# A change to a kernel

A Trainium2 kernel in raw Bass. Each change is traced through the code before it is run; then its result is given, and at the end why.

## The inputs

From the reference program:

~~~python
kernel_name = 'mk_flamingo_gated_d2_seqx_r4_4aa9a5'
~~~

The reference program's inputs, by name, type and shape:

~~~text
x: float32 [16, 256, 256]
ctx_768: float32 [16, 256, 192]
mask_BxS2_bk0: bool [16, 256]
g_xattn: float32 [2]
g_ffn: float32 [2]
L0_xattn_ln_x_g: float32 [192]
L0_xattn_ln_x_b: float32 [192]
L0_xattn_ln_l_g: float32 [256]
L0_xattn_ln_l_b: float32 [256]
L0_xattn_qn_g: float32 [64]
L0_xattn_kn_g: float32 [64]
L0_xattn_Wq: float32 [256, 256]
L0_xattn_Wkv: float32 [512, 192]
L0_xattn_Wlkv: float32 [512, 256]
L0_xattn_Wo: float32 [256, 256]
L0_xattn_bo: float32 [256]
L0_ffn_Wg: float32 [8, 256]
L0_ffn_W1: float32 [8, 352, 256]
L0_ffn_W2: float32 [8, 352, 256]
L0_ffn_W3: float32 [8, 256, 352]
L0_ffn_Ws1: float32 [352, 256]
L0_ffn_Ws2: float32 [352, 256]
L0_ffn_Ws3: float32 [256, 352]
L1_xattn_Wq: float32 [256, 256]
L1_xattn_bq: float32 [256]
L1_xattn_Wk: float32 [192, 256]
L1_xattn_bk: float32 [256]
L1_xattn_Wv: float32 [192, 256]
L1_xattn_bv: float32 [256]
L1_ffn_w_red: float32 [256, 16]
L1_ffn_wg: float32 [8, 16]
L1_ffn_W1: float32 [8, 256, 512]
L1_ffn_b1: float32 [8, 512]
L1_ffn_W2: float32 [8, 512, 256]
L1_ffn_b2: float32 [8, 256]
~~~

## The kernel

This version passes the check below. Parts that the changes do not touch are left out, as marked.

~~~python
import numpy as np
import concourse.bass as bass
from concourse import mybir
from contextlib import ExitStack
F32 = mybir.dt.float32
F16 = mybir.dt.float16
I32 = mybir.dt.int32
U8 = mybir.dt.uint8
ALU = mybir.AluOpType
ACT = mybir.ActivationFunctionType
AX = mybir.AxisListType
ds = bass.ds
P = 128
B, S, C = 16, 256, 256
DC = 192
H, D = 4, 64
T = S // P
KC = C // P
# ... lines 19 to 21 left out
CTX_CHUNKS = [(0, P), (P, DC - P)]
# ... lines 23 to 29 left out
WSCALE = 64.0
# ... lines 31 to 108 left out
def phase_constants(nc, a, g):
    with ExitStack() as c:
        sem = lambda n: phase_semaphore(nc, g, n)
# ... lines 112 to 147 left out
class Weights:
    def __init__(self, nc, g, a, c, layer):
# ... lines 150 to 161 left out
        sem = lambda n: phase_semaphore(nc, g, f"w{layer}_{n}")
# ... lines 163 to 183 left out
        act.sem_inc(self.g["carried_a"], 1)
# ... lines 185 to 192 left out
def count(value):
    return max(value, 0) if isinstance(value, int) else value
def within(i, n):
    return not isinstance(i, int) or 0 <= i < n
def over_batches(eng, first, step, last=B - 3, peeled=4):
    for n in range(first, peeled):
        step(n, n % 2)
    end = peeled + (last + 1 - peeled) // 2 * 2
    with eng.Fori(peeled, end - 1, 2) as n:
        step(n, 0)
        step(n + 1, 1)
    for n in range(end, B + 2):
        step(n, n % 2)
class Route:
    def __init__(self, nc, g, c, tag, K, SL, PR, RUN, rows, wg):
        self.nc, self.g, self.K, self.SL, self.PR, self.RUN, self.rows, self.wg = nc, g, K, SL, PR, RUN, rows, wg
        sb = lambda n, s, d=F32: c.enter_context(nc.sbuf_tensor(f"{tag}_{n}", s, d))
        sem = lambda n: phase_semaphore(nc, g, f"{tag}_{n}")
# ... lines 211 to 221 left out
        self.ex = sb("exps", [P, T, E + 1])
# ... lines 223 to 244 left out
        self.step = sem("route_step")
# ... lines 246 to 249 left out
    def pool_rstd(self, pool, n):
# ... lines 251 to 255 left out
        pool.sem_inc(self.rstd_ready, 1)
    def vector_stats(self, v, n, x):
        ch = Chain(v, self.stat_step, n * T)
        v.sem_inc(self.g["carried_v"], 1)
# ... lines 260 to 262 left out
        v.sem_inc(self.g["carried_v"], 1)
# ... lines 264 to 280 left out
    def act_cols(self, act, n, bank):
        act.wait_ge(self.logits_ready, count(n))
        act.wait_ge(self.z_turned, n + 1)
        act.activation(self.zT[:], bank, ACT.Copy).then_inc(self.cols_ready, 1)
# ... lines 285 to 290 left out
    def pe_prefix(self, pe, n, bank):
# ... lines 292 to 297 left out
        pe.matmul(bank[:, 2, :], g["ones"][:], self.A[:, 1, :], start=False, stop=True).then_inc(self.prefix_ready, 1)
    def act_exp(self, act, n):
        act.wait_ge(self.shifted_ready, n + 1)
        act.activation(self.ex[:], self.d[:], ACT.Exp).then_inc(self.exp_ready, 1)
    def vector_choose(self, v, n, p, logits, beside=None):
# ... lines 303 to 325 left out
        v.sem_inc(self.assigned_ready, 1)
# ... lines 327 to 329 left out
        v.sem_inc(self.shifted_ready, 1)
        assert ch.n == self.chosen_steps, ch.n
    def vector_slots(self, v, n, p, prefix):
# ... lines 333 to 353 left out
        v.sem_inc(self.idx_ready, 1)
        assert ch.n == self.steps, ch.n
    def act_tokens(self, act, n, p):
        act.wait_ge(self.scattered[p], count((n - p) * (8 * T)))
        act.wait_ge(self.stats_ready, n + 1)
        act.sem_inc(self.g["carried_a"], 1)
        act.activation(self.z[p][:, :, TOKEN:TOKEN + C], self.g["XR"][:, ds(n * T, T), :], ACT.Copy).then_inc(self.tokens_copied, 1)
    def pool_scatter(self, pool, n, p):
# ... lines 362 to 364 left out
        pool.sem_inc(self.g["carried"], 1)
# ... lines 366 to 374 left out
class Table:
    def __init__(self, nc, g, c, layer, space):
# ... lines 377 to 380 left out
        sem = lambda n: phase_semaphore(nc, g, f"t{layer}_{n}")
# ... lines 382 to 389 left out
        self.after, self.part, self.more = take(self.routed, E1), take(self.routed, E1), take(E, NT)
        self.tiota, self.tf, self.jiota, self.jf = take(tiles, dt=I32), take(tiles), take(NT, dt=I32), take(NT)
        self.cnt, self.nt, self.before, self.base, self.steps = take(E), take(E), take(E1), take(E1), take(E1)
        self.row, self.ex, self.runi = take(tiles), take(tiles), take(E, dt=I32)
        self.iotas, self.numbered, self.step, self.run_ready, self.padded = (sem(x) for x in ("iotas", "numbered", "step", "run_ready", "padded"))
# ... lines 395 to 404 left out
    def vector_table(self, v):
        RUN, g, tiles, routed, E1, dummy = self.RUN, self.g, self.tiles, self.routed, self.E1, self.dummy
        tf, jf, cnt, more, nt, before, base, steps = self.tf, self.jf, self.cnt, self.more, self.nt, self.before, self.base, self.steps
        after, part, row, ex = self.after, self.part, self.row, self.ex
# ... lines 409 to 411 left out
        v.sem_inc(self.run_ready, 1)
# ... lines 413 to 441 left out
def phase_attn0(nc, a, g):
    NS1 = DC - P
    with ExitStack() as c:
        sb = lambda n, s, d=F32: c.enter_context(nc.sbuf_tensor(f"a0_{n}", s, d))
        pb = lambda n: c.enter_context(nc.psum_tensor(f"a0_{n}", [P, 512], F32))
        sem = lambda n: phase_semaphore(nc, g, f"a0_{n}")
        halves = lambda n, shape: [sb(f"{n}_{x}", shape, F16) for x in ("high", "low")]
        wqs, wos, wls, wcs = halves("wq", [P, KC, C]), halves("wo", [P, KC, C]), halves("wlkv", [P, KC, 2 * C]), halves("wkv", [P, 2, 2 * C])
        PASSES = ((0, 0), (0, 1), (1, 0))
# ... lines 451 to 453 left out
        gains, gmax, gneg = sb("gain_rows", [P, 2, D]), sb("gain_bound", [P, 1]), sb("gain_products", [P, D])
        masku, maskf, bias = sb("mask_bytes", [P, B * T], U8), sb("mask_bias", [P, B, T]), sb("latent_bias", [P, 1])
# ... lines 456 to 459 left out
        lT, cT = sb("lat_cols", [P, KC, S]), sb("ctx_cols", [P, 2, S])
        lTs, cTs = halves("lat_cols", [P, KC, S]), halves("ctx_cols", [P, 2, S])
        qs, sq = sb("q_tokens", [P, T * H, D]), sb("q_squares", [P, T * H, D])
# ... lines 463 to 466 left out
        rr = [sb(f"k_scales{p}", [P, 16]) for p in range(2)]
        qTs = [halves(f"q_cols{p}", [P, 2, S]) for p in range(2)]
        kT = sb("k_cols", [P, 2, 2 * S])
        kTs = [halves(f"k_cols{p}", [P, 2, 2 * S]) for p in range(2)]
        va = [sb(f"v_ones{p}", [P, 4, H, D + 1]) for p in range(2)]
        pm = [sb(f"probs{i}", [P, 4, S]) for i in range(2)]
# ... lines 473 to 478 left out
        wl, wc = (x[:].rearrange("p j s -> p (j s)").rearrange("p (k c) -> p k c", k=KC) for x in pm)
        RB = [pb("front0"), pb("front1")]
        TA, TB = pb("tail_cols"), pb("tail_rows")
        SC = [pb("scores0"), pb("scores1")]
        O = [pb("out0"), pb("out1")]
        rt = Route(nc, g, c, "r0", 2, g["SL0"], g["PR0"], g["RUN0"], g["z0"], wg)
        weights, table, dummies_padded = Weights(nc, g, a, c, 0), Table(nc, g, c, 0, [x[:].rearrange("p j s -> p (j s)") for x in (pm[0], pm[1], ksq)]), sem("dummies_padded")
        consts_in, consts_ready, const_step = sem("consts_in"), sem("consts_ready"), sem("const_step")
        landed = [sem(f"landed{p}") for p in range(2)]
        s1_stats, s1_rstd, s1_norm, s1_turned, s1_cols = (sem(f"s1_{x}") for x in ("stats", "rstd", "norm", "turned", "cols"))
        proj_ready, freed_act, freed_dve = sem("proj_ready"), sem("proj_freed_act"), sem("proj_freed_dve")
        s1_ksq, s1_ssq, s1_ssk, s1_ss, s1_rq, s1_rr = (sem(f"s1_{x}") for x in ("ksq", "ssq", "ssk", "ss", "rq", "rr"))
        KSUM = TA[:, 0:16]
        s1_qn, s1_qturned, s1_qT = (sem(f"s1_{x}") for x in ("qn", "qturned", "qT"))
        scores, exps, pv = sem("scores"), sem("exps"), sem("pv")
        s2_on, s2_turned, s2_cols, s2_wo = (sem(f"s2_{x}") for x in ("on", "turned", "cols", "wo"))
        w_high, w_low, s1_high, s1_low, k_low, q_low, o_low = (sem(x) for x in ("w_high", "w_low", "s1_high", "s1_low", "k_low", "q_low", "o_low"))
        split = [(wq[:], [x[:] for x in wqs]), (wc[:, 0, :], [x[:, 0, :] for x in wcs]), (wc[0:NS1, 1, :], [x[0:NS1, 1, :] for x in wcs]),
                 (wl[:], [x[:] for x in wls]), (wo[:], [x[:] for x in wos])]
        d0, d1, d2, p1 = sem("dve_step0"), sem("dve_step1"), sem("dve_step2"), sem("pool_step1")
        D0, D1, D2, P1 = 4, 4, 4, 7
        loads = [(cols[:], a["cols0"]), (wq[:], a["wq0"].rearrange("(k p) f -> p k f", p=P)), (wo[:], a["wo0"].rearrange("(k p) f -> p k f", p=P)),
# ... lines 501 to 504 left out
                 (gains[:].rearrange("p k d -> p (k d)"), a["gains"].rearrange("(o n) -> o n", o=1).to_broadcast([P, 2 * D])),
                 (masku[:], a["mask"])]
        n_consts = 16 * len(loads)
        with nc.Block() as block:
            @block.sync
            def _(sp):
# ... lines 511 to 518 left out
                def step(n, q):
                    if within(n + 3, B):
                        load(n + 3, 1 - q)
                    if isinstance(n, int) and n == 2:
                        pad_dummies(sp, g, g["z0"], DUMMY0, dummies_padded)
                    if isinstance(n, int) and n == -3:
# ... lines 525 to 530 left out
                over_batches(sp, -3, step, B - 4)
# ... lines 532 to 536 left out
            def _(pool):
                def rstd(m):
# ... lines 539 to 547 left out
                    pool.sem_inc(s1_rstd, 1)
                    assert ch.n == P1, ch.n
                def squares(m, p):
                    pool.wait_ge(s1_ssk, count(m))
                    for i in range(2):
                        pool.wait_ge(freed_act, 3 * m + 2 + i)
                        ins = pool.tensor_tensor(ksq[:, i, :], kT[:, i, :], kT[:, i, :], ALU.mult)
                    ins.then_inc(s1_ksq, 1)
# ... lines 556 to 559 left out
                def k_scales(m, p):
                    pool.wait_ge(exps, count(16 * (m - 1)))
                    pool.wait_ge(s1_ss, m + 1)
                    pool.tensor_tensor(rr[p][:], ss[:, 8:24], g["mhalf"][:, 0:16], ALU.pow).then_inc(s1_rr, 1)
                def step(n, q):
                    if within(n + 2, B):
                        rstd(n + 2)
                    if within(n - 1, B):
                        rt.pool_rstd(pool, n - 1)
                    if within(n + 1, B):
                        squares(n + 1, 1 - q)
# ... lines 571 to 577 stand in the diff
                over_batches(pool, -2, step)
            @block.scalar
            def _(act):
# ... lines 581 to 627 stand in the diff
                    act.activation(onTs[0][:].rearrange("p k s -> p (k s)"), TA[:], ACT.Copy).then_inc(s2_cols, 1)
# ... lines 629 to 658 stand in the diff
                def split_weights():
                    for i, (w, halved) in enumerate(split):
                        v.wait_ge(w_high, i + 1)
                        v.scalar_tensor_tensor(halved[1], w, WSCALE, halved[0], ALU.mult, ALU.subtract).then_inc(w_low, 1)
                def constants():
                    v.wait_ge(consts_in, n_consts)
                    ch = Chain(v, const_step)
                    ch.link(v.tensor_scalar(gate64[:], g["gate"][:, 0:1], 1.0 / WSCALE, None, ALU.mult))
                    ch.link(v.scalar_tensor_tensor(gqk[:], gqk[:], D ** -0.5, knraw[:], ALU.mult, ALU.mult))
                    ch.link(v.tensor_tensor(gneg[:], gains[:, 0, :], gains[:, 1, :], ALU.mult))
                    ch.link(v.tensor_reduce(gmax[:], gneg[:], AX.X, ALU.max, apply_absolute_value=True))
                    ch.link(v.tensor_scalar(bias[:], gmax[:], -(D ** 0.5), None, ALU.mult))
                    ch.link(v.tensor_copy(maskf[:].rearrange("p b t -> p (b t)"), masku[:]))
                    ch.link(v.tensor_scalar(maskf[:], maskf[:], BIG, -BIG, ALU.mult, ALU.add))
                    ch.link(v.tensor_scalar(maskf[:], maskf[:], bias[:, 0:1], None, ALU.add))
                    ch.link(v.tensor_scalar(bo[:], bo[:], g["gate"][:, 0:1], None, ALU.mult))
                    for p in range(2):
                        ch.mark(v.memset(va[p][:, :, :, D:D + 1], 1.0))
                    ch.wait()
                    v.sem_inc(consts_ready, 3)
                chains = {}
                def pre_stats(m, p):
                    ch = chains["front"] = Chain(v, d0, m * D0)
# ... lines 682 to 687 left out
                    v.sem_inc(g["carried_v"], 1)
# ... lines 689 to 691 left out
                def pre_norm(m, p):
                    v.wait_ge(s1_turned, count(2 * m))
                    v.wait_ge(s1_rstd, m + 1)
                    x = XRTile(g["XR"], m)
                    for t in range(T):
# ... lines 697 to 705 stand in the diff
                    ins.then_inc(s1_low, 1)
                def front_k_low(m, p):
                    for i in range(2):
                        v.wait_ge(freed_act, 3 * m + 2 + i)
                        v.tensor_tensor(kTs[p][1][:, i, :], kT[:, i, :], kTs[p][0][:, i, :], ALU.subtract).then_inc(k_low, 1)
                def front_q_low(m, p):
                    v.wait_ge(s1_qT, m + 1)
                    v.scalar_tensor_tensor(qTs[p][1][:].rearrange("p k s -> p (k s)"), RB[1][:], gqk[:, 0:1],
                                           qTs[p][0][:].rearrange("p k s -> p (k s)"), ALU.mult, ALU.subtract).then_inc(q_low, 1)
# ... lines 715 to 717 left out
                def front_squares(m, p):
                    ch = chains["front1"] = Chain(v, d1, m * D1)
                    v.wait_ge(freed_act, 3 * m + 1)
# ... lines 721 to 723 left out
                    ch.mark(v.tensor_scalar(ss[:, 0:8], ss[:, 0:8], 1.0 / D, 1e-16, ALU.mult, ALU.max))
                    ch.wait()
                    v.sem_inc(s1_ssq, 1)
                def front_v(m, p, i):
                    v.tensor_scalar(va[p][:, 2 * i:2 * i + 2, :, 0:D].rearrange("p j h d -> p (j h) d"),
                                    RB[1 - i][:].rearrange("p (x d) -> p x d", d=D), 1.0 / WSCALE, None, ALU.mult).then_inc(freed_dve, 1)
                def front_sums(m):
                    ch = chains["front1"]
                    v.wait_ge(s1_rr, count(m))
                    ch.link(v.tensor_scalar(ss[:, 8:24], KSUM, 1.0 / D, 1e-16, ALU.mult, ALU.max))
                    v.sem_inc(s1_ss, 1)
                    assert ch.n == D1, ch.n
                def front_qn(m):
                    v.wait_ge(s1_qturned, count(m))
                    v.wait_ge(s1_rq, m + 1)
                    v.tensor_tensor(qn[:].rearrange("p t (h d) -> p (t h) d", d=D), qs[:], rq[:].unsqueeze(2).to_broadcast([P, 8, D]),
# ... lines 740 to 746 stand in the diff
                    ch.wait()
                    v.wait_ge(s2_turned, count(m))
                    for t in range(T):
                        ins = v.tensor_tensor(on[:, t, :].rearrange("p (h d) -> p h d", h=H), ov[t][:, :, 0:D],
                                              rs[:, t, :].unsqueeze(2).to_broadcast([P, H, D]), ALU.mult)
# ... lines 752 to 760 left out
                def step(n, q):
                    front, tail = within(n + 1, B), within(n - 1, B)
                    m = n - 1
                    if isinstance(n, int) and n == -1:
# ... lines 765 to 780 stand in the diff
                        tail_x1(m)
                    if within(n + 2, B):
                        pre_norm(n + 2, q)
                    if tail:
                        rt.vector_z(v, m, 1 - q, XRTile(g["XR"], m), True)
                    if front:
                        front_squares(n + 1, 1 - q)
                        front_k_low(n + 1, 1 - q)
                    if within(n + 1, weights.parts):
                        weights.low(v, n + 1, 1 - q)
# ... lines 791 to 797 stand in the diff
                        v.wait_ge(s1_ssk, n + 2)
                        front_v(n + 1, 1 - q, 1)
                        front_sums(n + 1)
                        front_q_low(n + 1, 1 - q)
                over_batches(v, -2, step)
                table.vector_table(v)
            @block.tensor
# ... lines 805 to 823 stand in the diff
                            for x, w in PASSES:
# ... lines 825 to 843 stand in the diff
                        for k, (o, r) in enumerate(CTX_CHUNKS):
                            for x, w in PASSES:
                                ins = pe.matmul(RB[1][:, t * C:(t + 1) * C], cTs[x][0:r, k, t * P:(t + 1) * P], wcs[w][0:r, k, C:2 * C],
                                                start=k + x + w == 0, stop=k == 1 and x == 1)
                    ins.then_inc(proj_ready, 1)
                def project_v_lat_key_sums(m):
                    pe.wait_ge(freed_act, 3 * m + 3)
                    for t in range(T):
                        for k in range(KC):
                            for x, w in PASSES:
                                pe.matmul(RB[0][:, t * C:(t + 1) * C], lTs[x][:, k, t * P:(t + 1) * P], wls[w][:, k, C:2 * C],
                                          start=k + x + w == 0, stop=k == KC - 1 and x == 1)
                            if t == 0 and k == 0:
                                pe.wait_ge(s1_ksq, m + 1)
                            jt = t * KC + k
                            for i in range(2):
                                ins = pe.matmul(KSUM[:, jt * 4 + i * 2:jt * 4 + i * 2 + 2], ksq[:, i, jt * P:(jt + 1) * P], g["headsel"][:], start=True, stop=True)
                    ins.then_inc(s1_ssk, 1)
                def turn_q(m):
                    pe.wait_ge(freed_dve, 2 * m + 1)
                    pe.wait_ge(s1_qn, m + 1)
                    for i in range(2):
# ... lines 866 to 894 stand in the diff
                    pe.wait_ge(s2_on, m + 1)
                    for k in range(KC):
                        for t in range(T):
                            ins = pe.transpose(TA[:, k * S + t * P:k * S + (t + 1) * P], on[:, t, k * P:(k + 1) * P], ident[:])
                    ins.then_inc(s2_turned, 1)
                def project_o(m):
                    pe.wait_ge(rt.idx_ready, count(m))
                    pe.wait_ge(o_low, m + 1)
                    for t in range(T):
                        for k in range(KC):
                            for x, w in PASSES:
                                ins = pe.matmul(TB[:, t * C:(t + 1) * C], onTs[x][:, k, t * P:(t + 1) * P], wos[w][:, k, :],
                                                start=k + x + w == 0, stop=k == KC - 1 and x == 1)
                    ins.then_inc(s2_wo, 1)
                def step(n, q):
                    core, front, tail = within(n, B), within(n + 1, B), within(n - 1, B)
                    m, f = n - 1, n + 1
# ... lines 912 to 950 stand in the diff
    def __getitem__(self, k):
        _, t, _ = k
        return self.xr[:, ds(self.n * T + t, 1), :].rearrange("p o c -> p (o c)")
# ... lines 954 to 981 left out
def over_tiles(eng, step, n, experts=None):
# ... lines 983 to 998 left out
def phase_experts(nc, a, g, layer, out=None):
# ... lines 1000 to 1010 left out
    with ExitStack() as c:
        sb = lambda n, s, d=F32: c.enter_context(nc.sbuf_tensor(f"e{layer}_{n}", s, d))
        pb = lambda n: c.enter_context(nc.psum_tensor(f"e{layer}_{n}", [P, 512], F32))
        sem = lambda n: phase_semaphore(nc, g, f"e{layer}_{n}")
# ... lines 1015 to 1038 left out
        with nc.Block() as block:
# ... lines 1040 to 1060 left out
            def _(pool):
                def step(s, q):
                    i, p = s - 2, (q - 2) % NY
                    if within(i, tiles):
                        pool.wait_ge(y_out, i + 1)
                        pool.sem_inc(g["carried"], 1)
# ... lines 1067 to 1115 left out
            def _(act):
                def step(s, q):
                    i, p = s + 1, (q + 1) % 2
                    if within(i, tiles):
                        act.wait_ge(first_done, count(i - 1))
                        act.wait_ge(turned, i + 1)
                        act.activation(xh[p][:].rearrange("p k s -> p (k s)"), ZT[:, 0:KC * P], ACT.Copy).then_inc(zhigh, 1)
                    i, p = s, q % 2
                    if within(i, tiles):
                        if layer == 0:
                            act.wait_ge(hidden_done, count(i))
                            act.wait_ge(first_done, i + 1)
                            act.activation(act_out[:], GU[p][0][:, 0:F], ACT.Silu, scale=1.0 / WSCALE).then_inc(act_done, 1)
# ... lines 1129 to 1133 left out
                    if within(i, tiles):
                        act.wait_ge(y_done, count(i - 1))
                        act.wait_ge(h_turned, i + 1)
                        act.activation(hh[p][:].rearrange("p k s -> p (k s)"), HT[p % NH][:, 0:HW], ACT.Copy).then_inc(hhigh, 1)
                    i, p = s - 2, q % 2
                    if within(i, tiles) and layer == 0:
                        act.wait_ge(stored[p], count((i - p) * 8))
                        act.wait_ge(y_done, i + 1)
                        act.activation(ys[p][:], Y[p][:, 0:C], ACT.Copy, scale=1.0 / WSCALE).then_inc(y_out, 1)
                over_tiles(act, step, tiles)
            @block.vector
            def _(v):
# ... lines 1146 to 1154 left out
                for bank in HT:
                    v.memset(bank[:], 0.0).then_inc(blank, 1)
                experts = experts_on(v)
                def step(s, q):
# ... lines 1159 to 1161 left out
                    if within(i, tiles) and layer == 1:
# ... lines 1163 to 1165 left out
                        v.scalar_tensor_tensor(act_out[:], GU[p][0][:, 0:F], 1.0 / WSCALE, g["b1"][:, ds(e * F, F)], ALU.mult, ALU.add).then_inc(biased, 1)
# ... lines 1167 to 1174 left out
                    if within(i, tiles) and layer == 0:
                        v.wait_ge(h_turned, count(i - 1))
                        v.wait_ge(act_done, i + 1)
                        v.scalar_tensor_tensor(hs[p][:], GU[p][1][:, 0:F], 1.0 / WSCALE, act_out[:], ALU.mult, ALU.mult).then_inc(hidden_done, 1)
# ... lines 1179 to 1184 left out
                    if within(i, tiles) and layer == 1:
# ... lines 1186 to 1192 left out
                        v.scalar_tensor_tensor(yb[p][:], Y[p][:, 0:C], 1.0 / WSCALE, g["b2"][:, ds(e * C, C)], ALU.mult, ALU.add).then_inc(y_biased, 1)
# ... lines 1194 to 1199 left out
def phase_attn1(nc, a, g):
    with ExitStack() as c:
        sb = lambda n, s, d=F32: c.enter_context(nc.sbuf_tensor(f"a1_{n}", s, d))
        pb = lambda n: c.enter_context(nc.psum_tensor(f"a1_{n}", [P, 512], F32))
        sem = lambda n: phase_semaphore(nc, g, f"a1_{n}")
# ... lines 1205 to 1218 left out
        lT, cT = sb("x_cols", [P, KC, S]), sb("ctx_cols", [P, 2, S])
        qT = [sb(f"q_cols{p}", [P, KC, S]) for p in range(2)]
        kT = [sb(f"k_cols{p}", [P, KC, S]) for p in range(2)]
        vt = [sb(f"v_tokens{p}", [P, T, C]) for p in range(2)]
        nmax, esum, rs = sb("minus_max", [P, T]), sb("exp_sum", [P, T]), sb("exp_rsum", [P, T])
        pm, pT = sb("probs", [P, T, S]), sb("prob_cols", [P, T, S])
        BT, BC = pb("turn"), pb("turn_ctx")
        PJ = [pb("proj0"), pb("proj1")]
        SC, PT, O, R = pb("scores"), pb("prob_turn"), pb("out"), pb("route")
# ... lines 1228 to 1232 left out
        slots_ready, s1_x2, s1_stats, s1_rstd, s1_norm, s1_turned, s1_cols = (sem(f"s1_{x}") for x in ("slots", "x2", "stats", "rstd", "norm", "turned", "cols"))
        proj_ready, freed_act, v_tokens, ones_ready = sem("proj_ready"), sem("proj_freed_act"), sem("v_tokens"), sem("ones_ready")
        numbered = sem("numbered")
        scored, maxed, expd, p_turned, p_cols, pv = (sem(x) for x in ("scored", "maxed", "expd", "p_turned", "p_cols", "pv"))
# ... lines 1237 to 1246 left out
        with nc.Block() as block:
# ... lines 1248 to 1277 left out
            def _(pool):
                pool.iota(numbers[:], pattern=[[P, T]], base=0, channel_multiplier=1).then_inc(numbered, 1)
                def fetch(n, p):
                    pool.wait_ge(slots_ready, n + 1)
                    pool.sem_inc(g["carried"], 1)
# ... lines 1283 to 1285 left out
                def rstd(m):
# ... lines 1287 to 1290 left out
                    pool.sem_inc(s1_rstd, 1)
# ... lines 1292 to 1308 left out
            def _(act):
                act.wait_ge(consts_in, n_consts)
                def columns(m):
                    act.wait_ge(proj_ready, count(3 * m))
# ... lines 1313 to 1316 left out
                    ins.then_inc(s1_cols, 1)
                def bias_q_or_k(m, p, i):
                    dst, b = ((qT, bq), (kT, bk))[i]
                    act.wait_ge(scored, count(m - 1))
                    act.wait_ge(proj_ready, 3 * m + 1 + i)
                    for k in range(KC):
                        ins = act.activation(dst[p][:, k, :], PJ[i][:, k * S:(k + 1) * S], ACT.Identity, bias=b[:, k:k + 1])
                    ins.then_inc(freed_act, 1)
                def copy_v(m, p):
                    act.wait_ge(pv, count(m - 1))
                    act.wait_ge(proj_ready, 3 * m + 3)
                    act.activation(vt[p][:].rearrange("p t c -> p (t c)"), BT[:], ACT.Copy).then_inc(v_tokens, 1)
                def exps(n):
# ... lines 1330 to 1338 left out
                def step(n, q):
                    core, front, tail = within(n, B), within(n + 1, B), within(n - 1, B)
# ... lines 1341 to 1364 left out
            def _(v):
# ... lines 1366 to 1442 left out
                def step(n, q):
                    core, front, tail = within(n, B), within(n + 1, B), within(n - 1, B)
# ... lines 1445 to 1478 left out
            def _(pe):
# ... lines 1480 to 1490 left out
                def turn(m, p):
                    pe.wait_ge(s1_norm, m + 1)
                    pe.wait_ge(v_tokens, count(m))
                    for k in range(KC):
                        for t in range(T):
                            pe.transpose(BT[:, k * S + t * P:k * S + (t + 1) * P], xn[:, t, k * P:(k + 1) * P], ident[:])
                    pe.wait_ge(landed_c[p], (m - p) * 8 + 16)
                    for k, (o, w) in enumerate(CTX_CHUNKS):
                        for t in range(T):
                            ins = pe.transpose(BC[0:w, k * S + t * P:k * S + (t + 1) * P], cin[p][:, t, o:o + w], ident[:])
                    ins.then_inc(s1_turned, 1)
                def project_qk(m):
                    pe.wait_ge(s1_cols, m + 1)
                    pe.wait_ge(freed_act, count(2 * m - 1))
                    for i in range(KC):
                        for k in range(KC):
                            ins = pe.matmul(PJ[0][:, i * S:(i + 1) * S], wq[:, k, i * P:(i + 1) * P], lT[:, k, :], start=k == 0, stop=k == KC - 1)
                    ins.then_inc(proj_ready, 1)
                    pe.wait_ge(freed_act, count(2 * m))
                    for i in range(KC):
                        for k, (o, w) in enumerate(CTX_CHUNKS):
                            ins = pe.matmul(PJ[1][:, i * S:(i + 1) * S], wk[0:w, k, i * P:(i + 1) * P], cT[0:w, k, :], start=k == 0, stop=k == 1)
                    ins.then_inc(proj_ready, 1)
# ... lines 1514 to 1518 left out
                def score(n, p):
                    pe.wait_ge(freed_act, 2 * n + 2)
                    pe.wait_ge(expd, count(n))
                    for t in range(T):
                        for k in range(KC):
                            ins = pe.matmul(SC[:, t * S:(t + 1) * S], qT[p][:, k, t * P:(t + 1) * P], kT[p][:, k, :], start=k == 0, stop=k == KC - 1)
                    ins.then_inc(scored, 1)
# ... lines 1526 to 1532 left out
                def products(n, p):
                    pe.wait_ge(v_tokens, n + 1)
                    pe.wait_ge(p_cols, n + 1)
                    for t in range(T):
                        for j in range(T):
                            ins = pe.matmul(O[:, t * C:(t + 1) * C], pT[:, j, t * P:(t + 1) * P], vt[p][:, j, :], start=j == 0, stop=j == T - 1)
                    ins.then_inc(pv, 1)
                def step(n, q):
                    core, front, tail = within(n, B), within(n + 1, B), within(n - 1, B)
# ... lines 1542 to 1600 left out
~~~

## The check

Each version is built for the chip and then run in the instruction-level simulator with its race detector on. The run must end, and the outputs must be finite and agree with the reference within bounds. A version can fail by a data race, a semaphore race, a deadlock, NaN or inf, wrong values, a read of memory that it has not written, or a refusal by the build. The simulator fills memory that was never written with NaN and refuses most reads of bytes that still belong to an earlier tile.

## Change 1, to the kernel above

~~~diff
--- before.py
+++ after.py
@@ -571,7 +571,7 @@
                         q_scales(n + 1)
                         k_scales(n + 1, 1 - q)
                     if isinstance(n, int) and n == B + 1:
-                        pool.wait_ge(pv, 4 * B)
+                        pool.wait_ge(pv, 8 * B)
                         table.pool_iotas(pool)
                     if within(n - 2, B):
                         rt.pool_scatter(pool, n - 2, q)
@@ -581,47 +581,51 @@
                 act.wait_ge(consts_in, n_consts)
                 for w, halved in split:
                     act.activation(halved[0], w, ACT.Copy, scale=WSCALE).then_inc(w_high, 1)
-                def front_cols(m):
+                def front_lat_cols(m):
                     act.wait_ge(s1_ssk, count(m))
                     act.wait_ge(s1_turned, 2 * m + 1)
                     for k in range(KC):
                         ins = act.activation(lT[:, k, :], RB[0][:, k * S:(k + 1) * S], ACT.Identity, bias=lnb[:, k:k + 1], scale=lng[:, k:k + 1])
                     ins.then_inc(s1_cols, 1)
+                def front_ctx_cols(m):
                     act.wait_ge(s1_turned, 2 * m + 2)
                     for k, (o, w) in enumerate(CTX_CHUNKS):
                         ins = act.activation(cT[0:w, k, :], RB[1][0:w, k * S:(k + 1) * S], ACT.Identity, bias=cnb[0:w, k:k + 1], scale=cng[0:w, k:k + 1])
                     ins.then_inc(s1_cols, 1)
+                def front_lat_high(m):
+                    act.wait_ge(s1_cols, 2 * m + 1)
+                    act.activation(lTs[0][:], lT[:], ACT.Copy).then_inc(s1_high, 1)
+                def front_ctx_high(m):
                     act.wait_ge(s1_cols, 2 * m + 2)
-                    act.activation(lTs[0][:], lT[:], ACT.Copy).then_inc(s1_high, 1)
                     for k, (o, w) in enumerate(CTX_CHUNKS):
                         ins = act.activation(cTs[0][0:w, k, :], cT[0:w, k, :], ACT.Copy)
                     ins.then_inc(s1_high, 1)
-                def front_qk(m, p):
+                def front_q_tokens(m):
                     act.wait_ge(s1_qn, count(m))
                     act.wait_ge(proj_ready, 4 * m + 1)
                     act.activation(qs[:].rearrange("p h d -> p (h d)"), RB[0][:], ACT.Copy, scale=1.0 / WSCALE).then_inc(freed_act, 1)
-                    act.wait_ge(s1_ksq, count(m))
-                    act.wait_ge(scores, count(4 * (m - 1)))
-                    for i in range(2):
-                        act.wait_ge(proj_ready, 4 * m + 2 + i)
-                        act.activation(kT[:, i, :], RB[1 - i][:], ACT.Copy, scale=1.0 / WSCALE)
-                        act.activation(kTs[p][0][:, i, :], RB[1 - i][:], ACT.Copy, scale=1.0 / WSCALE).then_inc(freed_act, 1)
+                def front_k(m, p, i):
+                    if i == 0:
+                        act.wait_ge(s1_ksq, count(m))
+                        act.wait_ge(scores, count(8 * (m - 1)))
+                    act.wait_ge(proj_ready, 4 * m + 2 + i)
+                    act.activation(kT[:, i, :], RB[1 - i][:], ACT.Copy, scale=1.0 / WSCALE)
+                    act.activation(kTs[p][0][:, i, :], RB[1 - i][:], ACT.Copy, scale=1.0 / WSCALE).then_inc(freed_act, 1)
                 def front_q(m, p):
                     act.wait_ge(s1_qturned, m + 1)
                     act.activation(qTs[p][0][:].rearrange("p k s -> p (k s)"), RB[1][:], ACT.Copy, scale=gqk[:, 0:1]).then_inc(s1_qT, 1)
-                def pair_exps(m, p, pair, jp):
-                    act.wait_ge(scores, 4 * m + 2 * pair + jp + 1)
-                    if pair == 0 and jp == 0:
+                def exps_of(m, p, i):
+                    pair, jt = divmod(i, 4)
+                    act.wait_ge(pv, count(8 * m + i - 3))
+                    act.wait_ge(scores, 8 * m + i + 1)
+                    if i == 0:
                         act.wait_ge(s1_rr, m + 1)
-                    for j in range(2):
-                        jt = jp + 2 * (1 - j)
+                    act.sem_inc(g["carried_a"], 1)
+                    for x in range(2):
+                        h = 2 * pair + x
                         b = maskf[:, ds(m, 1), jt] if jt < 2 else bias[:, 0:1]
-                        for side in range(2):
-                            h = 2 * pair + side
-                            if jp == 0 and j == 0:
-                                act.wait_ge(pv, count(4 * m + h - 1) if pair else count(4 * m - 1 + side))
-                            act.activation(pm[side][:, jt, :], SC[side][:, j * S:(j + 1) * S], ACT.Exp, bias=b,
-                                           scale=rr[p][:, jt * 4 + h:jt * 4 + h + 1]).then_inc(exps, 1)
+                        act.activation(pm[x][:, jt, :], SC[x][:, 0:S], ACT.Exp, bias=b,
+                                       scale=rr[p][:, jt * 4 + h:jt * 4 + h + 1]).then_inc(exps, 1)
                 def tail_cols(m):
                     act.wait_ge(s2_wo, count(m))
                     act.wait_ge(s2_turned, m + 1)
@@ -629,30 +633,47 @@
                 def step(n, q):
                     core, front, tail = within(n, B), within(n + 1, B), within(n - 1, B)
                     if core:
-                        pair_exps(n, q, 0, 0)
+                        exps_of(n, q, 0)
+                    if front:
+                        front_lat_high(n + 1)
+                    if core:
+                        exps_of(n, q, 1)
+                    if front:
+                        front_ctx_cols(n + 1)
                     if tail:
                         tail_cols(n - 1)
-                    if front:
-                        front_cols(n + 1)
-                    if core:
-                        pair_exps(n, q, 0, 1)
+                    if core:
+                        exps_of(n, q, 2)
+                    if front:
+                        front_ctx_high(n + 1)
                     if within(n + 1, weights.parts):
                         weights.high(act, n + 1, 1 - q)
-                    if front:
-                        front_qk(n + 1, 1 - q)
-                    if core:
-                        pair_exps(n, q, 1, 0)
+                    if core:
+                        exps_of(n, q, 3)
+                    if front:
+                        front_q_tokens(n + 1)
+                    if core:
+                        exps_of(n, q, 4)
+                    if front:
+                        front_k(n + 1, 1 - q, 0)
+                    if core:
+                        exps_of(n, q, 5)
+                    if front:
+                        front_k(n + 1, 1 - q, 1)
                     if tail:
                         rt.act_cols(act, n - 1, TA[:].rearrange("p (k s) -> p k s", k=KC))
                     if core:
-                        pair_exps(n, q, 1, 1)
+                        exps_of(n, q, 6)
+                        exps_of(n, q, 7)
                     if tail:
                         rt.act_exp(act, n - 1)
                     if isinstance(n, int) and n == -1:
                         act.wait_ge(consts_ready, 1)
                     if front:
                         front_q(n + 1, 1 - q)
-                over_batches(act, -1, step)
+                    if within(n + 2, B):
+                        front_lat_cols(n + 2)
+                over_batches(act, -2, step)
                 table.pad(act, range(1, E, 2))
             @block.vector
             def _(v):
@@ -697,9 +718,10 @@
                         v.tensor_scalar(xn[:, t, :], x[:, t, :], mv[:, t, 0:1], r1[:, t:t + 1], ALU.subtract, ALU.mult)
                         ins = v.tensor_scalar(cn[:, t, :], cin[p][:, t, :], mv[:, 2 + t, 0:1], r1[:, 2 + t:3 + t], ALU.subtract, ALU.mult)
                     ins.then_inc(s1_norm, 1)
-                def front_low(m):
+                def front_lat_low(m):
                     v.wait_ge(s1_high, 2 * m + 1)
                     v.tensor_tensor(lTs[1][:], lT[:], lTs[0][:], ALU.subtract).then_inc(s1_low, 1)
+                def front_ctx_low(m):
                     v.wait_ge(s1_high, 2 * m + 2)
                     for k, (o, w) in enumerate(CTX_CHUNKS):
                         ins = v.tensor_tensor(cTs[1][0:w, k, :], cT[0:w, k, :], cTs[0][0:w, k, :], ALU.subtract)
@@ -740,7 +762,7 @@
                                     ALU.mult).then_inc(s1_qn, 1)
                 def tail_on(m):
                     ch = chains["tail"] = Chain(v, d2, m * D2)
-                    v.wait_ge(pv, 4 * m + 4)
+                    v.wait_ge(pv, 8 * m + 8)
                     ov = [O[t][:, 0:H * (D + 1)].rearrange("p (h e) -> p h e", h=H) for t in range(T)]
                     for t in range(T):
                         ch.mark(v.reciprocal(rs[:, t, :], ov[t][:, :, D]))
@@ -765,16 +787,18 @@
                         split_weights()
                     if tail:
                         tail_on(m)
+                    if front:
+                        front_lat_low(n + 1)
                     if isinstance(n, int) and n == B + 1:
                         table.vector_numbers(v)
                     if within(n - 2, B):
                         rt.vector_slots(v, n - 2, q, TB[:, 128:128 + (T + 1) * E].rearrange("p (t e) -> p t e", t=T + 1))
                     if tail:
                         tail_o_low(m)
+                    if front:
+                        front_ctx_low(n + 1)
                     if within(n + 2, B):
                         pre_stats(n + 2, q)
-                    if front:
-                        front_low(n + 1)
                     if isinstance(n, int) and n == -1:
                         constants()
                     if tail:
@@ -791,7 +815,7 @@
                     if tail:
                         rt.vector_choose(v, m, 1 - q, TB[:, 0:T * E].rearrange("p (t e) -> p t e", t=T))
                     if front:
-                        v.wait_ge(pv, count(4 * n))
+                        v.wait_ge(pv, count(8 * n))
                         v.wait_ge(proj_ready, 4 * n + 8)
                         front_v(n + 1, 1 - q, 0)
                         front_qn(n + 1)
@@ -805,19 +829,20 @@
             def _(pe):
                 pe.wait_ge(consts_in, n_consts)
                 ident = g["ident"]
-                def turn(m):
+                def turn_lat(m):
                     pe.wait_ge(s1_norm, m + 1)
                     pe.wait_ge(freed_dve, count(2 * m))
                     for k in range(KC):
                         for t in range(T):
                             ins = pe.transpose(RB[0][:, k * S + t * P:k * S + (t + 1) * P], xn[:, t, k * P:(k + 1) * P], ident[:])
                     ins.then_inc(s1_turned, 1)
+                def turn_ctx(m):
                     pe.wait_ge(q_low, count(m))
                     for t in range(T):
                         for k, (o, w) in enumerate(CTX_CHUNKS):
                             ins = pe.transpose(RB[1][0:w, k * S + t * P:k * S + (t + 1) * P], cn[:, t, o:o + w], ident[:])
                     ins.then_inc(s1_turned, 1)
-                def project_qk(m):
+                def project_q(m):
                     pe.wait_ge(s1_low, 2 * m + 1)
                     for t in range(T):
                         for k in range(KC):
@@ -825,19 +850,20 @@
                                 ins = pe.matmul(RB[0][:, t * C:(t + 1) * C], lTs[x][:, k, t * P:(t + 1) * P], wqs[w][:, k, :],
                                                 start=k + x + w == 0, stop=k == KC - 1 and x == 1)
                     ins.then_inc(proj_ready, 1)
-                    pe.wait_ge(s1_low, 2 * m + 2)
-                    for i in range(2):
-                        bank = RB[1 - i]
-                        if i == 1:
-                            pe.wait_ge(freed_act, 3 * m + 1)
-                        for k, (o, r) in enumerate(CTX_CHUNKS):
-                            for x, w in PASSES:
-                                pe.matmul(bank[:, 0:S], wcs[w][0:r, k, i * P:(i + 1) * P], cTs[x][0:r, k, :], start=k + x + w == 0, stop=k == 1 and x == 1)
-                        for k in range(KC):
-                            for x, w in PASSES:
-                                ins = pe.matmul(bank[:, S:2 * S], wls[w][:, k, i * P:(i + 1) * P], lTs[x][:, k, :],
-                                                start=k + x + w == 0, stop=k == KC - 1 and x == 1)
-                        ins.then_inc(proj_ready, 1)
+                def project_k(m, i):
+                    bank = RB[1 - i]
+                    if i == 0:
+                        pe.wait_ge(s1_low, 2 * m + 2)
+                    else:
+                        pe.wait_ge(freed_act, 3 * m + 1)
+                    for k, (o, r) in enumerate(CTX_CHUNKS):
+                        for x, w in PASSES:
+                            pe.matmul(bank[:, 0:S], wcs[w][0:r, k, i * P:(i + 1) * P], cTs[x][0:r, k, :], start=k + x + w == 0, stop=k == 1 and x == 1)
+                    for k in range(KC):
+                        for x, w in PASSES:
+                            ins = pe.matmul(bank[:, S:2 * S], wls[w][:, k, i * P:(i + 1) * P], lTs[x][:, k, :],
+                                            start=k + x + w == 0, stop=k == KC - 1 and x == 1)
+                    ins.then_inc(proj_ready, 1)
                 def project_v_ctx(m):
                     pe.wait_ge(freed_act, 3 * m + 2)
                     for t in range(T):
@@ -866,29 +892,29 @@
                         for t in range(T):
                             ins = pe.transpose(RB[1][:, i * S + t * P:i * S + (t + 1) * P], qn[:, t, i * P:(i + 1) * P], ident[:])
                     ins.then_inc(s1_qturned, 1)
-                def score(m, p, pair, jp):
-                    i = 2 * pair + jp
-                    pe.wait_ge(exps, count(16 * m + 4 * i))
+                def score(m, p, i):
+                    pair, jt = divmod(i, 4)
+                    pe.wait_ge(exps, count(16 * m + 2 * i))
                     if i == 0:
                         pe.wait_ge(q_low, m + 1)
                         pe.wait_ge(k_low, 2 * m + 2)
-                    for j in range(2):
-                        jt = jp + 2 * (1 - j)
-                        for x, w in PASSES:
-                            for side in range(2):
-                                lo = side * D
-                                ins = pe.matmul(SC[side][:, j * S:(j + 1) * S], kTs[p][w][lo:lo + D, pair, jt * P:(jt + 1) * P],
-                                                qTs[p][x][lo:lo + D, pair, :], start=x + w == 0, stop=x == 1)
+                    for x, w in PASSES:
+                        for half in range(2):
+                            lo = half * D
+                            ins = pe.matmul(SC[half][:, 0:S], kTs[p][w][lo:lo + D, pair, jt * P:(jt + 1) * P],
+                                            qTs[p][x][lo:lo + D, pair, :], start=x + w == 0, stop=x == 1)
                     ins.then_inc(scores, 1)
-                def products(m, p, h):
-                    if h == 0:
+                def products(m, p, i):
+                    pair, jt = divmod(i, 4)
+                    if i == 0:
                         pe.wait_ge(freed_dve, 2 * m + 2)
                         pe.wait_ge(s2_on, count(m))
-                    pe.wait_ge(exps, 16 * m + 8 * (h // 2) + 8)
-                    for t in range(T):
-                        for jt in range(4):
-                            ins = pe.matmul(O[t][:, h * (D + 1):(h + 1) * (D + 1)], pm[h % 2][:, jt, t * P:(t + 1) * P], va[p][:, jt, h, :],
-                                            start=jt == 0, stop=jt == 3)
+                    pe.wait_ge(exps, 16 * m + 2 * i + 2)
+                    for x in range(2):
+                        h = 2 * pair + x
+                        for t in range(T):
+                            ins = pe.matmul(O[t][:, h * (D + 1):(h + 1) * (D + 1)], pm[x][:, jt, t * P:(t + 1) * P], va[p][:, jt, h, :],
+                                            start=i + x == 0, stop=i + x == 8)
                     ins.then_inc(pv, 1)
                 def turn_o(m):
                     pe.wait_ge(rt.cols_ready, count(m))
@@ -912,39 +938,58 @@
                     if isinstance(n, int) and n == 0:
                         pe.wait_ge(consts_ready, 2)
                     if core:
-                        score(n, q, 0, 0)
+                        score(n, q, 0)
+                    if front:
+                        turn_ctx(f)
                     if within(n - 2, B):
                         rt.pe_prefix(pe, n - 2, TB[:, 128:128 + (T + 1) * E].rearrange("p (t e) -> p t e", t=T + 1))
                     if tail:
                         turn_o(m)
-                    if front:
-                        turn(f)
-                    if core:
-                        score(n, q, 0, 1)
+                    if core:
+                        score(n, q, 1)
+                        products(n, q, 0)
+                    if isinstance(n, int) and n == -1:
+                        pe.wait_ge(w_low, len(split))
+                    if front:
+                        project_q(f)
+                    if core:
+                        score(n, q, 2)
+                        products(n, q, 1)
                     if tail:
                         project_o(m)
-                    if isinstance(n, int) and n == -1:
-                        pe.wait_ge(w_low, len(split))
-                    if front:
-                        project_qk(f)
-                    if core:
-                        products(n, q, 0)
-                        products(n, q, 1)
-                        score(n, q, 1, 0)
+                    if core:
+                        score(n, q, 3)
+                        products(n, q, 2)
+                    if front:
+                        project_k(f, 0)
+                    if core:
+                        score(n, q, 4)
+                        products(n, q, 3)
+                    if front:
+                        project_k(f, 1)
+                    if core:
+                        score(n, q, 5)
+                        products(n, q, 4)
                     if tail:
                         rt.pe_turn(pe, m, 1 - q, TA[:].rearrange("p (k s) -> p k s", k=KC))
-                    if core:
-                        score(n, q, 1, 1)
+                    if front:
+                        project_v_ctx(f)
+                    if core:
+                        score(n, q, 6)
+                        products(n, q, 5)
                     if tail:
                         rt.pe_logits(pe, m, TB[:, 0:T * E].rearrange("p (t e) -> p t e", t=T))
-                    if front:
-                        project_v_ctx(f)
+                    if core:
+                        score(n, q, 7)
+                    if front:
                         project_v_lat_key_sums(f)
                         turn_q(f)
                     if core:
-                        products(n, q, 2)
-                        products(n, q, 3)
-                over_batches(pe, -1, step)
+                        products(n, q, 6)
+                        products(n, q, 7)
+                    if within(n + 2, B):
+                        turn_lat(n + 2)
+                over_batches(pe, -2, step)
 class XRTile:
     def __init__(self, xr, n):
         self.xr, self.n = xr, n
~~~

### Trace

1. Hunks in order.
 - Pool: the end wait becomes `pv` 8 * B.
 - ACT front: `front_cols` splits into lat cols, ctx cols, lat high and ctx high. `front_qk` splits into `front_q_tokens` and `front_k(i)`. The scores wait becomes 8 * (m - 1).
 - ACT exps: `exps_of(m, p, i)` for i = 0..7 reads `SC[x][:, 0:S]`, writes `pm[x][:, jt, :]` and adds an increment of `carried_a`.
 - ACT step: reordered, starts at -2, lat cols run for n + 2.
 - DVE: `front_low` splits and moves earlier; `pv` counts become 8m + 8 and 8n.
 - PE: `turn` splits; `project_qk` becomes `project_q` and `project_k`. `score` and `products` are per key tile, O accumulates across calls, and `turn_lat(n + 2)` ends the step.

2. Counts per batch. `score` increments once per i, so `scores` is 8m + i + 1. `exps_of` increments twice, so `exps` totals 16 per batch, as `k_scales` expects with 16 * (m - 1). `products` increments `pv` 8 times, giving 8m + i + 1. Pool's 8 * 16 = 128 is the final total.

3. Do the SC banks race? `score(m, i)` waits `exps` 16m + 2i, meaning both exps of i - 1 are finished. `exps_of` waits `scores` 8m + i + 1, set on the last matmul; the Trainium skill's TensorE page says matmuls complete in program order, so half 0 is finished too. The halves are rows 0-63 and 64-127, and they go to separate banks. SC alternates strictly.

4. Is `pm` overwritten early? Slot jt = i % 4 was last read by `products` i - 4. For m = 0, i = 4 the wait is `pv` ≥ 1, after products(0,0). For m = 1, i = 0 it is 5, after products(0,4), the last reader of jt 0. For i = 3 it is 8, products(0,7). For m = 15, i = 7 it is 124, products(15,3). `products(m, i)` waits `exps` 16m + 2i + 2, exactly both sides written.

5. Accumulation in O. `start=i + x == 0` holds only at i = 0, x = 0, once for each t, on h = 0 columns. That clears the written bits of the whole 2 KiB bank of O[t]. Head 1 at i = 0 finds clear bits and overwrites; heads 2 and 3 at i = 4 do too, and no later start hits O. Heads 0 and 1 add for i = 1..3, and 2 and 3 for i = 5..7. `stop` comes only at i = 7, x = 1; the Trainium skill's PSUM page says the last flag has no observable effect. The next batch's start waits `s2_on` count(m), so tail_on(m - 1) has read O; tail_on waits `pv` 8m + 8. Sums over four jt cover the same set as before, since mask index, scale column and key slice all use the same jt.

6. RB[0] life with the early lat turn. `turn_lat(m)` waits `freed_dve` 2m, both front_v of m - 1; i = 1 reads RB[0] and is that bank's last use, as `turn_q` uses RB[1]. `front_lat_cols(m)` reads it after `s1_turned` 2m + 1. `project_q` overwrites after `s1_low` 2m + 1, which follows high and cols. `project_k(m, 1)` waits `freed_act` 3m + 1, the q copy.

7. RB[1]: `turn_ctx(m)` waits `q_low` m, and q_low(m - 1) follows ACT's read through `s1_qT`. It lacks a wait on `s1_norm`; PE's earlier turn_lat(m) holds that wait for xn and cn together. `project_k(m, 0)` waits `s1_low` 2m + 2, after the ctx columns were read. `project_v_ctx` waits 3m + 2, after k part 0.

8. Counter order. `s1_turned`: lat0 (n = -2), ctx0, lat1 (n = -1), ctx1; so 2m + 1 and 2m + 2 keep their meaning. `s1_cols` alternates alike. `s1_high` and `s1_low` go lat, ctx each step. Each of these comes from one engine only, so no foreign increment can satisfy a wait.

9. lT, lTs, cT, cTs. lat_cols(m) waits `s1_ssk` m, the end of all PE reads of lTs and cTs for m - 1, themselves after `s1_low`. The later high and ctx functions for m follow on ACT. xn and cn: pre_norm(m) waits `s1_turned` 2m, which is ctx(m - 1).

10. kT and kTs. `front_k` i = 0 waits `s1_ksq` m (Pool's reads) and `scores` 8(m - 1), meaning all of batch m - 2, the last on this parity. Has DVE finished reading kT of m - 1? exps_of(m - 1, 0) earlier on ACT waited a score that itself waited `k_low` 2m. Closed. va[p] is rewritten after `pv` 8n, all products of n - 1.

11. Deadlock walk, middle step n, f = n + 1. PE score0 needs q_low, k_low from step n - 1. ACT exps0 needs pv 8n - 3, earlier on PE, then lat_high. DVE tail_on needs pv 8n, then lat_low. PE turn_ctx, prefix and turn_o (after tail_on), score1, products0, project_q. ACT exps1, ctx_cols, tail_cols; DVE tail_o_low; PE score2, products1, project_o. ACT exps2 needs score2, which precedes project_o; then ctx_high, DVE ctx_low.

12. Later half: exps3 needs score3 after project_o, whose o_low came from tail_cols before exps2. project_k0 needs ctx_low. q_tokens, exps4, k0, exps5, k1 have project_k0 and k1 ahead of score4 and score5 with only earlier exps required. act_cols needs the z turn, which follows products4; DVE vector_z precedes its front_squares. v_ctx needs k0; score6 needs exps5; logits come after act_cols. exps6 and exps7 need score6 and score7, both before v_lat. act_exp needs vector_choose, which needs logits. Then front_v0, qn, v_lat, turn_q, front_v1, products 6 and 7, turn_lat. No cycle appears.

13. Ends. n = -2: pre_norm(0), turn_lat(0), lat_cols(0) with zero counts; PE and ACT waited `consts_in`. n = -1: turn_ctx(0), then w_low before project_q(0); consts_ready before front_q. The loop runs n = 4..13, so n + 2 reaches 15; at 14 `within` is false. Every lat turn exists once.

14. TA: key sums still follow pe_logits, and turn_o waits s2_on, later on DVE than front_sums. The route waits for prefix, turn and logits are left out; their relative order on PE is unchanged. `carried_a` is only incremented in printed lines.

15. Weighing: no fault found. The riskiest new access is the interleaved accumulation of four heads in O[t]; the single start at i = 0, guarded by `pe.wait_ge(s2_on, count(m))`, closes it. The remaining risk sits in left-out lines and checks of the open groups. The forecast is a pass.

Verdict before the run: it passes the check (chance of passing: 85 in 100).

### Result

The version passed the check.

## Why change 1 passed

A near version failed with a data race:

~~~text
PsumBankConflict: PSUM bank conflict (core 0): Activation READ(a0_scores0) and the earlier PE WRITE(a0_scores0) both use PSUM bank 4, partitions 0-31, and nothing orders them: the earlier instruction is PE instruction #91 and engine Activation is only synchronized with PE instructions through #86.
Prior Instruction I-3293 :  PE Matmult out=[dt.float32@a0_scores0_set+256:[[512, 128], [1, 256]]] in=[dt.float16@a0_q_cols0_low_set:[[512, 64], [1, 256]], dt.float16@a0_k_cols0_high_set+128:[[1024, 64], [1, 128]]] start_tensor_calc=False stop_tensor_calc=True tile_size=(64, 128) tile_position=(0, 0) 
[cut]
~~~

From that version to this one (the hunks that bear on the fault; 8 others are left out):

~~~diff
--- before.py
+++ after.py
@@ -621,8 +621,9 @@
                     if i == 0:
                         act.wait_ge(s1_rr, m + 1)
+                    act.sem_inc(g["carried_a"], 1)
                     for x in range(2):
                         h = 2 * pair + x
                         b = maskf[:, ds(m, 1), jt] if jt < 2 else bias[:, 0:1]
-                        act.activation(pm[x][:, jt, :], SC[x][:, (i % 2) * S:(i % 2 + 1) * S], ACT.Exp, bias=b,
+                        act.activation(pm[x][:, jt, :], SC[x][:, 0:S], ACT.Exp, bias=b,
                                        scale=rr[p][:, jt * 4 + h:jt * 4 + h + 1]).then_inc(exps, 1)
                 def tail_cols(m):
@@ -888,5 +895,5 @@
                 def score(m, p, i):
                     pair, jt = divmod(i, 4)
-                    pe.wait_ge(exps, count(16 * m + 2 * i - 2))
+                    pe.wait_ge(exps, count(16 * m + 2 * i))
                     if i == 0:
                         pe.wait_ge(q_low, m + 1)
@@ -895,5 +902,5 @@
                         for half in range(2):
                             lo = half * D
-                            ins = pe.matmul(SC[half][:, (i % 2) * S:(i % 2 + 1) * S], kTs[p][w][lo:lo + D, pair, jt * P:(jt + 1) * P],
+                            ins = pe.matmul(SC[half][:, 0:S], kTs[p][w][lo:lo + D, pair, jt * P:(jt + 1) * P],
                                             qTs[p][x][lo:lo + D, pair, :], start=x + w == 0, stop=x == 1)
                     ins.then_inc(scores, 1)
@@ -908,5 +915,5 @@
                         for t in range(T):
                             ins = pe.matmul(O[t][:, h * (D + 1):(h + 1) * (D + 1)], pm[x][:, jt, t * P:(t + 1) * P], va[p][:, jt, h, :],
-                                            start=jt == 0, stop=jt == 3)
+                                            start=i + x == 0, stop=i + x == 8)
                     ins.then_inc(pv, 1)
                 def turn_o(m):
~~~

Scores are most exposed: PE fills a bank that ACT empties. Here `score` waits `exps` at `count(16 * m + 2 * i)`, so both exps of tile i - 1 have completed before either SC bank is written. `exps_of` waits `scores` at `8 * m + i + 1`. The two engines strictly alternate on each bank.

The near version waited only for `count(16 * m + 2 * i - 2)` and placed odd tiles at `(i % 2) * S`. PE could then write tile i into one half while ACT still read tile i - 1 from the other half of the same 2 KiB bank. The message shows such a write at `a0_scores0_set+256`, against an Activation read of bank 4, partitions 0-31, with nothing ordering them. The bytes are disjoint, but the message counts by bank. The Trainium skill's PSUM page gives the same rule for hardware: two engines on one bank and quadrant collide, even at disjoint columns.

A second risk is the open sums in O. The single `start=i + x == 0` clears each O bank once, and every later head overwrites its own clear columns before adding. The near version's `start=jt == 0` would let head 1's start clear head 0's bits between head 0's tiles, losing head 0's first partial sum; that consequence was not run.

The trace in hindsight. The forecast was right. Step 3 decided it: its wait at 16m + 2i is exactly what the near version lacked, and step 5 closes the accumulation. The recounts hold: 124 for m = 15, i = 7 is products(15,3), and `proj_ready` 4n + 8 is `project_v_ctx(n + 1)`. The pass settles, for the simulator only, step 12's deadlock walk and step 14's route ordering, which rested partly on left-out lines.

To carry over. When a change splits PSUM work into finer handoffs between PE and another engine, check that the wait before each write covers the other engine's reads of the whole bank in the quadrants written, not only of the written half, and that no second start falls among interleaved sums in one bank and quadrant.
